# A change to a kernel

A Trainium2 kernel in raw Bass. Each change is traced through the code before it is run; then its result is given, and at the end why.

## The inputs

From the reference program:

~~~python
kernel_name = 'mk_decoder_postln_d1_seqx_r4_3c0ffb'
~~~

The reference program's inputs, by name, type and shape:

~~~text
x: float32 [16, 512, 256]
ctx_512: float32 [16, 64, 128]
L0_attn_pre_norm_w: float32 [256]
L0_attn_in_proj_w: float32 [768, 256]
L0_attn_short_w: float32 [768, 1, 3]
L0_attn_short_b: float32 [768]
L0_attn_log_poles: float32 [256, 16, 1]
L0_attn_residues: float32 [256, 16]
L0_attn_D_skip: float32 [256]
L0_attn_out_proj_w: float32 [256, 256]
L0_attn_post_norm_w: float32 [256]
L0_attn_l1_w: float32 [672, 256]
L0_attn_l2_w: float32 [672, 256]
L0_attn_l3_w: float32 [256, 672]
L0_xattn_Wk: float32 [256, 256]
L0_xattn_bk: float32 [256]
L0_xattn_Wq: float32 [256, 256]
L0_xattn_bq: float32 [256]
L0_xattn_Wv: float32 [256, 256]
L0_xattn_bv: float32 [256]
L0_xattn_Wck: float32 [128, 256]
L0_xattn_bck: float32 [256]
L0_xattn_Wcq: float32 [256, 256]
L0_xattn_bcq: float32 [256]
L0_xattn_Wcv: float32 [128, 256]
L0_xattn_bcv: float32 [256]
L0_xattn_Wp: float32 [256, 256]
L0_xattn_bp: float32 [256]
L0_ffn_U1: float32 [256, 64]
L0_ffn_V1: float32 [64, 1024]
L0_ffn_b1: float32 [1024]
L0_ffn_U2: float32 [1024, 64]
L0_ffn_V2: float32 [64, 256]
L0_ffn_b2: float32 [256]
~~~

## The kernel

This version passes the check below. Parts that the changes do not touch are left out, as marked.

~~~python
import math
from contextlib import ExitStack
import concourse.bass as bass
from concourse import mybir
F32 = mybir.dt.float32
F32R = mybir.dt.float32r
BF16 = mybir.dt.bfloat16
ALU = mybir.AluOpType
ACT = mybir.ActivationFunctionType
AX_X = mybir.AxisListType.X
P = 128
B, T, D = 16, 512, 256
KT = D // P
QT = T // P
S = 16
C = 32
NC = T // C
G = D // 4
# ... lines 19 to 21 left out
RMS_EPS, LN_EPS = 1e-6, 1e-5
H, CL = 16, 64
def wait(eng, sem, value):
    if not isinstance(value, int) or value > 0:
        eng.wait_ge(sem, value)
# ... lines 27 to 34 left out
def over_late(eng, count, step):
    for n in range(4):
        step(n, n % 2)
    with eng.Fori(2, count // 2 - 1, 1) as pair:
        step(2 * pair, 0)
        step(2 * pair + 1, 1)
    for n in (count - 2, count - 1):
        step(n, n % 2)
def is_last(n, count=None):
    return isinstance(n, int) and n == (count or B) - 1
def loads(b, par):
    return 8 * (b - par) + 16
class Names:
    def __init__(self, nc, ctx, tag):
        self.nc, self.ctx, self.tag, self.semaphores = nc, ctx, tag, []
    def sb(self, name, shape, dt=F32, side=None):
        return self.ctx.enter_context(self.nc.sbuf_tensor(f"{self.tag}_{name}", shape, dt, side=side))
    def place(self, name, shape, dt, offset):
        return self.nc.alloc_sbuf_tensor_at(f"{self.tag}_{name}", shape, dt, offset=offset)
    def psum(self, name, shape, dt=F32):
        return self.ctx.enter_context(self.nc.psum_tensor(f"{self.tag}_{name}", shape, dt))
    def sem(self, name):
        self.semaphores.append(self.ctx.enter_context(self.nc.semaphore(f"{self.tag}_{name}")))
        return self.semaphores[-1]
# ... lines 59 to 68 left out
def products3(pe, out, left, right, first=True, last=True):
    n = len(left)
    for k, ((lh, ll), (rh, rl)) in enumerate(zip(left, right)):
        pe.matmul(out, lh, rh, start=first and k == 0, stop=False)
        pe.matmul(out, ll, rh, start=False, stop=False)
        mm = pe.matmul(out, lh, rl, start=False, stop=last and k == n - 1)
    return mm
class Filters:
    def __init__(self, nc, ctx):
# ... lines 78 to 85 left out
        self.h = n.sb("h", [P, KT, 2 * C])
        self.toep = n.sb("toep", [P, G, C])
# ... lines 88 to 91 left out
        self.loads = 16 * (4 + 11)
class GatedWeights:
    def __init__(self, nc, ctx):
        n = Names(nc, ctx, "gw")
        self.ident = n.sb("ident", [P, P], side="right")
        self.wsc = n.sb("wsc", [P, KT], side="right")
        self.wo, self.wg, self.wu, self.wd = (
            [n.sb(f"{name}{i}", shape, F32R, side="right") for i in range(2)]
            for name, shape in (("wo", [P, KT, D]), ("wg", [P, KT, FW]), ("wu", [P, KT, FW]), ("wd", [P, FT, D])))
        self.wt = [n.sb(f"wt{i}", [P, KT, P], F32R, side="right") for i in range(2)]
        self.par_loaded, self.w_high, self.w_low = (n.sem(s) for s in ("par_loaded", "w_high", "w_low"))
        self.w_loaded = [n.sem(f"w_loaded{i}") for i in range(5)]
class Early:
    def __init__(self, nc, ctx, offset):
        n = Names(nc, ctx, "ea")
        self.size = 0
        def place(name, shape, dt=F32):
            at = offset + self.size
            self.size += -(-math.prod(shape[1:]) * (2 if dt == BF16 else 4) // 32) * 32
            return n.place(name, shape, dt, at)
        self.ident = place("ident", [P, P])
        self.heads = place("heads", [P, H // KT])
        self.w_hi = [place(f"w_hi{i}", [P, KT, D], F32R) for i in range(5)]
        self.w_lo = [place(f"w_lo{i}", [P, KT, D], F32R) for i in range(5)]
        self.wc = place("wc", [P, 2, D])
        self.bias = place("bias", [P, 3, KT])
        self.bck = place("bck", [P, KT])
        self.brow = place("brow", [P, 3, D])
        self.xin = place("xin", [P, QT, D])
        self.ctx2 = place("ctx2", [P, 2, CL])
        self.kept = self.size
        self.raw = [place(f"raw{i}", [P, KT, D]) for i in range(5)]
        self.par_loaded, self.w_loaded, self.w_high, self.w_low, self.x_loaded, self.ctx_loaded, self.x1_stored = (
            n.sem(s) for s in ("par_loaded", "w_loaded", "w_high", "w_low", "x_loaded", "ctx_loaded", "x1_stored"))
        self.pars = 6
class FeedWeights:
    RANK, HID = 64, 1024
    def __init__(self, nc, ctx):
        self.n = Names(nc, ctx, "fw")
        self.par_loaded, self.w_high, self.w_low, self.zeroed, self.x2_stored = (
            self.n.sem(s) for s in ("par_loaded", "w_high", "w_low", "zeroed", "x2_stored"))
        self.x_loaded = [self.n.sem(f"x_loaded{i}") for i in range(2)]
    def put(self, offset):
        self.end = offset
        def place(name, shape, dt=F32):
            at = self.end
            self.end += -(-math.prod(shape[1:]) * 4 // 32) * 32
            return self.n.place(name, shape, dt, at)
        self.ident = place("ident", [P, P])
        self.raw_u1 = place("raw_u1", [P, KT, 2, self.RANK])
        self.raw_v1 = place("raw_v1", [P, self.HID])
        self.raw_u2 = place("raw_u2", [P, self.HID // P, self.RANK])
        self.raw_v2 = place("raw_v2", [P, D])
        self.u1 = [place(f"u1{i}", [P, KT, 2 * self.RANK], F32R) for i in range(2)]
        self.v1 = [place(f"v1{i}", [P, self.HID], F32R) for i in range(2)]
        self.v2 = [place(f"v2{i}", [P, D], F32R) for i in range(2)]
        self.bias1 = place("bias1", [P, self.HID // P])
        self.bias2 = place("bias2", [P, D])
        self.xin = [place(f"xin{i}", [P, QT, D]) for i in range(2)]
def project(nc, x, w_in, w_scale, taps, tap_bias, c_ident, xv_all, x2_d,
            f, lp_rows, lp_cols, res_cols, lp_chan, res_chan, skip, c_left, c_ramp, c_lag, c_qmask, c_gmask, c_notfirst,
# ... lines 153 to 160 stand in the diff
        w_raw = n.sb("w_raw", [P, KT, 3 * D])
        w_hi = n.sb("w_hi", [P, KT, 3 * D], F32R)
        w_lo = n.sb("w_lo", [P, KT, 3 * D], F32R)
        wsc = n.sb("wsc", [P, KT])
        tap = n.sb("tap", [P, CT, 3])
        tb = n.sb("tb", [P, CT])
        xin = [n.sb(f"xin{i}", [P, QT, D]) for i in range(2)]
        xn = [n.sb(f"xn{i}", [P, QT, D]) for i in range(2)]
        ss = [n.sb(f"ss{i}", [P, QT]) for i in range(2)]
# ... lines 170 to 186 stand in the diff
        z_ready, tap2_done, tap1_done, tap0_done, gated, chunked = (
            n.sem(s) for s in ("z_ready", "tap2_done", "tap1_done", "tap0_done", "gated", "chunked"))
        side_set, side_added = n.sem("side_set"), n.sem("side_added")
        pool_settled = n.sem("pool_settled")
        ctx.callback(n.clear)
# ... lines 192 to 208 stand in the diff
                                 bass.AP(lp_rows.tensor, q * G * S, [[0, C], [1, G * S]])).then_inc(f.loaded, 16)
                for dst, src in ((f.lc, lp_cols), (f.rc, res_cols), (f.lch, lp_chan), (f.rch, res_chan), (f.dsk, skip),
                                 (f.left, c_left), (f.ramp, c_ramp), (f.lag, c_lag), (f.qmask, c_qmask), (f.gmask, c_gmask),
                                 (f.notfirst, c_notfirst)):
                    sp.dma_start(dst[:], src).then_inc(f.loaded, 16)
            def store_filters():
                sp.wait_ge(f.filt_set, 2 * KT + 1)
                for k in range(KT):
                    sp.dma_start(bass.AP(filt_d.tensor, k * C * 2 * C, [[G * 2 * C, 4], [2 * C, C], [1, 2 * C]]),
                                 f.h[:, k, :]).then_inc(f.filt_out, 16)
# ... lines 219 to 262 stand in the diff
                    act.activation(f.to_end[:], f.lr[:], ACT.Exp, scale=f.left[:, 0:1]).then_inc(f.exp_out, 1)
                    act.activation(f.lam[:], f.lc[:], ACT.Exp, scale=float(C)).then_inc(f.exp_out, 1)
                elif stage == 1:
                    for k in range(KT):
                        act.wait_ge(f.exp_in, k + 1)
                        act.activation(f.hexp[:, k], f.hexp[:, k], ACT.Exp).then_inc(f.exp_out, 1)
# ... lines 269 to 311 stand in the diff
                    for k in range(KT):
                        pool.tensor_tensor(f.hexp[:, k], f.lch[:, k].unsqueeze(1).to_broadcast([P, C, S]),
                                           f.lag[:].unsqueeze(2).to_broadcast([P, C, S]), ALU.mult).then_inc(f.exp_in, 1)
                elif stage == 1:
                    pool.tensor_tensor(f.readout[:], f.lc[:].unsqueeze(2).to_broadcast([P, G // 2, C]),
                                       f.ramp[:].unsqueeze(1).to_broadcast([P, G // 2, C]), ALU.mult).then_inc(f.exp_in, 1)
                elif stage == 2:
                    for k in range(KT):
                        pool.wait_ge(f.exp_out, 3 + k)
                        pool.tensor_tensor(f.hexp[:, k], f.hexp[:, k], f.rch[:, k].unsqueeze(1).to_broadcast([P, C, S]),
                                           ALU.mult).then_inc(f.read_set, 1)
                else:
# ... lines 324 to 366 stand in the diff
            def sum_filters():
                dve.wait_ge(f.filt_set, 1)
                for k in range(KT):
                    dve.wait_ge(f.read_set, k + 1)
# ... lines 371 to 379 stand in the diff
                dve.tensor_scalar(w_raw[:, k, :], w_raw[:, k, :], wsc[:, k:k + 1], None, ALU.mult).then_inc(w_scaled, 1)
            dve.wait_ge(w_scaled, KT)
# ... lines 382 to 416 stand in the diff
    R = 4
    with ExitStack() as ctx:
        n = Names(nc, ctx, "lv")
        enter = [n.sb(f"enter{i}", [P, 2, 4, 2, S]) for i in range(R)]
        inside = [n.sb(f"inside{i}", [P, 2, 4, C]) for i in range(R)]
        leave = [n.sb(f"leave{i}", [P, 2, 4, C]) for i in range(R)]
        carry = [n.sb(f"carry{i}", [P, W]) for i in range(2)]
        state = [n.sb(f"state{i}", [P, W + 1]) for i in range(2)]
        raws = [n.sb("raw_o", [P, KT, D]), n.sb("raw_g", [P, KT, FW]), n.sb("raw_u", [P, KT, FW]), n.sb("raw_t", [P, KT, P]),
                n.sb("raw_d", [P, FT, D])]
        ps_u = [n.psum(f"ps_u{i}", [P, 512]) for i in range(2)]
        ps_y = [[n.psum(f"ps_y{i}{g}", [P, 512]) for g in range(2)] for i in range(2)]
        zeroed, built, carry_set, gathered, scanned, restarted, summed, stored = (
            n.sem(s) for s in ("zeroed", "built", "carry_set", "gathered", "scanned", "restarted", "summed", "stored"))
        block = ctx.enter_context(nc.Block())
        def over_pairs(eng, step):
            for p in range(R):
                step(p, p)
            with eng.Fori(1, NP // R - 1, 1) as turn:
                for i in range(R):
                    step(R * turn + i, i)
            for p in range(NP - R, NP):
                step(p, p % R)
        WEIGHTS = {NP - 4: (0, 1), NP - 3: (2, 3), NP - 2: (4,)}
        weights = (gw.wo, gw.wg, gw.wu, gw.wt, gw.wd)
        @block.sync
        def _(sp):
            for k, w in enumerate((w_out, w_gate, w_up, w_tail, w_down)):
                sp.dma_start(raws[k][:], w).then_inc(gw.w_loaded[k], 16)
            sp.dma_start(gw.ident[:], c_ident).then_inc(gw.par_loaded, 16)
            sp.dma_start(gw.wsc[:], w_scale).then_inc(gw.par_loaded, 16)
        @block.scalar
        def _(act):
            def weight_high(k):
                act.wait_ge(gw.w_loaded[k], 16)
                hi = weights[k][0]
                if k in (1, 2, 3):
                    act.wait_ge(gw.par_loaded, 32)
                    for j in range(KT):
                        act.activation(hi[:, j, :], raws[k][:, j, :], ACT.Copy, scale=gw.wsc[:, j:j + 1]).then_inc(gw.w_high, 1)
                else:
                    act.activation(hi[:], raws[k][:], ACT.Copy).then_inc(gw.w_high, 1)
            def step(p, i):
                act.wait_ge(summed, 2 * p + 2)
                for g in range(2):
                    act.activation(group(xv_all, 2 * p + g),
                                   ps_y[i % 2][g][:, 0:W].rearrange("p (b n) -> p b n", n=NC), ACT.Copy).then_inc(stored, 1)
                if isinstance(p, int):
                    for k in WEIGHTS.get(p, ()):
                        weight_high(k)
            over_pairs(act, step)
        @block.gpsimd
        def _(pool):
# ... lines 470 to 472 left out
            def step(p, i):
                wait(pool, summed, 2 * (p - R + 1))
                diagonal = bass.AP(enter[i][:].tensor, enter[i][:].offset, [enter[i][:].ap[0], [9 * S, 2], [2 * S, 4], [1, S]])
                pool.tensor_tensor(diagonal,
                                   f.to_end[:, bass.ds(2 * p, 2), :].unsqueeze(2).to_broadcast([P, 2, 4, S]),
                                   f.qmask[:].unsqueeze(1).unsqueeze(3).to_broadcast([P, 2, 4, S]), ALU.mult).then_inc(built, 1)
                pool.tensor_tensor(inside[i][:],
                                   f.toep[:, bass.ds(2 * p, 2), :].unsqueeze(2).to_broadcast([P, 2, 4, C]),
                                   f.qmask[:].unsqueeze(1).unsqueeze(3).to_broadcast([P, 2, 4, C]), ALU.mult).then_inc(built, 1)
                pool.tensor_tensor(leave[i][:].rearrange("p g q i -> p (g q) i"),
                                   f.readout[:, bass.ds(p, 1), :].to_broadcast([P, 8, C]),
                                   f.gmask[:].rearrange("p g q -> p (g q)").unsqueeze(2).to_broadcast([P, 8, C]),
                                   ALU.mult).then_inc(built, 1)
            over_pairs(pool, step)
        @block.tensor
        def _(pe):
            def gather(p, i):
                pe.wait_ge(built, 3 * p + 1)
                wait(pe, scanned, p - 1)
                for g in range(2):
                    mm = pe.matmul(ps_u[i % 2][:, 0:W].rearrange("p (b n) -> p b n", n=NC),
                                   enter[i][:, g].rearrange("p q g s -> p (q g s)"),
                                   group(xv_all, 2 * p + g), start=g == 0, stop=g == 1)
                mm.then_inc(gathered, 1)
            gather(0, 0)
            gather(1, 1)
            def step(p, i):
                pe.wait_ge(built, 3 * (p + 1))
                wait(pe, stored, 2 * (p - 1))
                for g in range(2):
                    pe.matmul(ps_y[i % 2][g][:, 0:W].rearrange("p (b n) -> p b n", n=NC), inside[i][:, g].rearrange("p q i -> p (q i)"),
                              group(xv_all, 2 * p + g), start=True, stop=False)
                if not (isinstance(p, int) and p + 2 >= NP):
                    gather(p + 2, (i + 2) % R)
                pe.wait_ge(restarted, p + 1)
                for g in range(2):
                    pe.matmul(ps_y[i % 2][g][:, 0:W], leave[i][:, g].rearrange("p q i -> p (q i)"),
                              state[i % 2][:, 0:W], start=False, stop=True).then_inc(summed, 1)
            over_pairs(pe, step)
        @block.vector
        def _(dve):
            def weight_low(k):
                hi, lo = weights[k]
                dve.wait_ge(gw.w_high, (1, 3, 5, 7, 8)[k])
                if k in (1, 2, 3):
                    for j in range(KT):
                        dve.scalar_tensor_tensor(lo[:, j, :], raws[k][:, j, :], gw.wsc[:, j:j + 1], hi[:, j, :].bitcast(F32),
                                                 ALU.mult, ALU.subtract).then_inc(gw.w_low, 1)
                else:
                    dve.tensor_tensor(lo[:], raws[k][:], hi[:].bitcast(F32), ALU.subtract).then_inc(gw.w_low, 1)
            def step(p, i):
                par = i % 2
                wait(dve, scanned, p - 1)
                dve.tensor_scalar(carry[par][:], f.notfirst[:], f.lam[:, bass.ds(p, 1)], None, ALU.mult).then_inc(carry_set, 1)
# ... lines 527 to 529 left out
                dve.tensor_tensor_scan(state[par][:, 1:W + 1], carry[par][:], ps_u[par][:, 0:W], 0.0,
                                       ALU.mult, ALU.add).then_inc(scanned, 1)
# ... lines 532 to 537 left out
def mlp(nc, x, x2_d, gw, xv_all, x1_d, early, c_ident, c_heads, w_qkcv, w_ctx, w_proj, b_qkc, b_ck, b_rows, ctx_t):
    with ExitStack() as ctx:
        n = Names(nc, ctx, "ml")
        ident, wo, wg, wu, wt, wd = gw.ident, gw.wo, gw.wg, gw.wu, gw.wt, gw.wd
        x2 = n.sb("x2", [P, KT, T])
        xin = n.sb("xin", [P, QT, D])
# ... lines 544 to 557 left out
        ss, ms, rstd, mhalf, lnv, lnr, less, shift = (
            n.sb(s, [P, QT]) for s in ("ss", "ms", "rstd", "mhalf", "lnv", "lnr", "less", "shift"))
        bn, mv = n.sb("bn", [P, QT, 6]), n.sb("mv", [P, QT, 2])
        ps_o = n.psum("ps_o", [P, QT, D])
        ps_t = n.psum("ps_t", [P, KT, T])
# ... lines 563 to 565 left out
        x2_loaded, x_loaded, y_fetched = (n.sem(s) for s in ("x2_loaded", "x_loaded", "y_fetched"))
        unchunked, gated, y2_high, y2_low, out_ready, y1_set = (
            n.sem(s) for s in ("unchunked", "gated", "y2_high", "y2_low", "out_ready", "y1_set"))
        squared, ms_set, rstd_set, normed, turned, high_set, low_set, xy_set = (
            n.sem(s) for s in ("squared", "ms_set", "rstd_set", "normed", "turned", "high_set", "low_set", "xy_set"))
# ... lines 571 to 582 left out
        def _(sp):
            def load_x2(b):
                wait(sp, unchunked, KT * b)
                sp.dma_start(turned_y[:].rearrange("p g n -> p (g n)"),
                             xv_all[:, bass.ds(b, 1)].rearrange("p o g n -> p (o g n)")).then_inc(y_fetched, 16)
                wait(sp, gated, b)
                sp.dma_start(x2[:], x2_d[bass.ds(b, 1)].rearrange("o p k t -> (o p) k t")).then_inc(x2_loaded, 16)
            def load_x(b):
                wait(sp, xy_set, b)
                sp.dma_start(xin[:], x[bass.ds(b, 1)].rearrange("o (q p) d -> p (o q) d", p=P)).then_inc(x_loaded, 16)
            def store(b):
                sp.wait_ge(x1_set, QT * (b + 1))
                sp.dma_start(x1_d[bass.ds(b, 1)].rearrange("o p q d -> (o p) q d"), r[:]).then_inc(x1_stored, 16)
            def load_early():
# ... lines 597 to 600 left out
                sp.dma_start(early.xin[:], x1_d[0:1].rearrange("o p q d -> (o p) q d")).then_inc(early.x_loaded, 16)
                for dst, src in ((early.ident, c_ident), (early.heads, c_heads), (early.wc, w_ctx), (early.bias, b_qkc),
                                 (early.bck, b_ck)):
                    sp.dma_start(dst[:], src).then_inc(early.par_loaded, 16)
# ... lines 605 to 612 left out
            def step(b, par):
                if not (isinstance(b, int) and b + 2 >= B):
                    load_x2(b + 2)
                    load_x(b + 2)
                if not (isinstance(b, int) and b == 0):
                    store(b - 1)
                if isinstance(b, int) and b == B - 2:
                    load_early()
# ... lines 621 to 623 left out
        def _(act):
# ... lines 625 to 631 left out
            def squares(b):
                act.wait_ge(y1_set, b + 1)
                wait(act, turned, b)
                for q in range(QT):
                    act.activation(yn[:, q, :], y1[:, q, :], ACT.Square, accum_out=ss[:, q:q + 1]).then_inc(squared, 1)
            def high(b, par):
                act.wait_ge(turned, b + 1)
                wait(act, fed, FT * (b - 1))
                act.activation(t_hi[par][:], ps_t[:], ACT.Copy).then_inc(high_set, 1)
# ... lines 641 to 647 left out
            def norm(b):
                act.wait_ge(rstd_set, b + 1)
                for q in range(QT):
                    act.activation(yn[:, q, :], y1[:, q, :], ACT.Copy, scale=rstd[:, q:q + 1]).then_inc(normed, 1)
            def layernorm(b):
                act.wait_ge(lnr_set, 2 * b + 2)
                for q in range(QT):
                    act.activation(r[:, q, :], r[:, q, :], ACT.Identity, bias=shift[:, q:q + 1],
                                   scale=lnr[:, q:q + 1]).then_inc(x1_set, 1)
# ... lines 657 to 684 left out
        def _(pool):
# ... lines 686 to 691 left out
            def root(b):
                pool.wait_ge(squared, QT * (b + 1))
                settle(pool, pool_settled)
                pool.tensor_scalar(ms[:], ss[:], 1.0 / D, RMS_EPS, ALU.mult, ALU.add).then_inc(ms_set, 1)
                pool.wait_ge(ms_set, b + 1)
                wait(pool, normed, QT * b)
                pool.tensor_tensor(rstd[:], ms[:], mhalf[:], ALU.pow).then_inc(rstd_set, 1)
# ... lines 699 to 717 left out
            def step(b, par):
                for k in range(FT):
                    pool.wait_ge(m_high, FT * b + k + 1)
                    pool.tensor_tensor(m_lo[slot(k, par)][rows(k), :], m[k % 2][rows(k), :],
                                       m_hi[slot(k, par)][rows(k), :].bitcast(F32), ALU.subtract).then_inc(m_low, 1)
                    if k == 0 and not is_last(b):
                        root(b + 1)
                    if k == 1 and not is_last(b):
                        residual(b + 1, 1 - par)
                    if k == 2 and not (isinstance(b, int) and b + 2 >= B):
                        y2_rest(b + 2)
                    if k == 3 and not (isinstance(b, int) and b == 0):
                        ln_root(b - 1)
# ... lines 731 to 733 left out
        def _(pe):
# ... lines 735 to 737 left out
            def out_product(b):
                pe.wait_ge(y2_low, b + 1)
                wait(pe, r_set, b - 2)
                for q in range(QT):
                    toks = slice(q * P, (q + 1) * P)
                    mm = products3(pe, ps_o[:, q, :], [(y2_hi[:, k, toks], y2_lo[:, k, toks]) for k in range(KT)],
                                   [(wo[0][:, k, :], wo[1][:, k, :]) for k in range(KT)])
                mm.then_inc(out_ready, 1)
            def turn(b):
                pe.wait_ge(normed, QT * (b + 1))
                wait(pe, low_set, b)
                for k in range(KT):
                    for q in range(QT):
                        mm = pe.transpose(ps_t[:, k, q * P:(q + 1) * P], yn[:, q, k * P:(k + 1) * P], ident[:])
                mm.then_inc(turned, 1)
            def down(b, par):
                pe.wait_ge(m_low, FT * (b + 1))
                pe.wait_ge(y1_set, B if isinstance(b, int) and b + 3 > B else b + 3)
                for q in range(QT):
                    toks = slice(q * P, (q + 1) * P)
                    mm = products3(pe, ps_o[:, q, :],
# ... lines 759 to 763 left out
            def step(b, par):
                pe.wait_ge(low_set, b + 1)
                for k in range(FT):
                    wait(pe, prod_done, FT * b + k - 1)
                    right = [(t_hi[par][:, j, :], t_lo[par][:, j, :]) for j in range(KT)]
                    if k < FT - 1:
                        cols = slice(k * P, (k + 1) * P)
                        products3(pe, ps_g[k % 2][:], [(wg[0][:, j, cols], wg[1][:, j, cols]) for j in range(KT)], right)
                        mm = products3(pe, ps_u[k % 2][:], [(wu[0][:, j, cols], wu[1][:, j, cols]) for j in range(KT)], right)
                    else:
                        mm = products3(pe, ps_g[k % 2][:], [(wt[0][:, j, :], wt[1][:, j, :]) for j in range(KT)], right)
# ... lines 775 to 784 left out
        def _(dve):
# ... lines 786 to 803 left out
            def low(b, par):
                dve.wait_ge(high_set, b + 1)
                dve.tensor_tensor(t_lo[par][:], ps_t[:], t_hi[par][:].bitcast(F32), ALU.subtract).then_inc(low_set, 1)
# ... lines 807 to 844 left out
HD, CC = 16, 128
HE = H // KT
ROWS = 6 * HD
VW = 32
SCALE = float(HD) ** -0.5
HG = 4
# ... lines 851 to 860 left out
RING = 8
# ... lines 862 to 866 left out
BANKS = 3
BANK = {j: p % BANKS for p, j in enumerate(JOBS)}
# ... lines 869 to 875 left out
ON_BANK = {kind: [[j for j in jobs if BANK[j] == i] for i in range(BANKS)] for kind, jobs in MEMBERS.items()}
# ... lines 877 to 881 left out
def attend(nc, x1_d, ctx_t, early, parts_d, x2_d,
           fw, c_ident_f, w_u1, w_v1, b1, w_u2, w_v2, b2):
    with ExitStack() as ctx:
        n = Names(nc, ctx, "at")
        n.sb("early", [P, early.kept // 4])
        ident, heads, w_hi, w_lo, wc = early.ident, early.heads, early.w_hi, early.w_lo, early.wc
        bias, bck, brow, xin, ctx2 = early.bias, early.bck, early.brow, early.xin, early.ctx2
        ident16, mask16, ones = n.sb("ident16", [P, P], BF16), n.sb("mask16", [P, HG, P], BF16), n.sb("ones", [P, 64], BF16)
        x_hi, x_lo = n.sb("x_hi", [P, KT, T], F32R), n.sb("x_lo", [P, KT, T], F32R)
# ... lines 891 to 916 left out
        mhalf, lnv, lnr = (n.sb(s, [P, QT]) for s in ("mhalf", "lnv", "lnr"))
# ... lines 918 to 922 left out
        par_loaded, w_low, x_loaded, ctx_loaded = early.par_loaded, early.w_low, early.x_loaded, early.ctx_loaded
        const_set, ones_set, ones_made, keys_set = (n.sem(s) for s in ("const_set", "ones_set", "ones_made", "keys_set"))
        res_loaded, x2_stored = n.sem("res_loaded"), fw.x2_stored
# ... lines 926 to 947 left out
        def clear(job, b):
            i, kind = BANK[job], CLASS[job]
            own = ON_BANK[kind][i]
# ... lines 951 to 1046 left out
        def _(pe):
# ... lines 1048 to 1051 left out
            def cleared(names, name, b):
                for i in range(BANKS):
                    own = [j for j in names if BANK[j] == i]
                    if own:
                        pe.wait_ge(*clear(own[-1], b))
            def job(name, b, npar):
                kind, i = name[0], int(name[1]) if name[1].isdigit() else 0
                bank = ps_j[BANK[name]]
                everything = slice(0, T)
                if kind == "t":
                    pe.wait_ge(x_loaded, 16 * (b + 1))
                    for q in range(QT):
                        mm = pe.transpose(bank[:, q * P:(q + 1) * P], xin[:, q, i * P:(i + 1) * P], ident[:])
                elif name in ("kc", "vc"):
                    pe.wait_ge(ctx_loaded, 32 * (b + 1))
                    if name == "kc":
                        for k in range(KT):
                            mm = pe.matmul(bank[:, k * CL:(k + 1) * CL], wc[:, 0, k * P:(k + 1) * P], ctx2[:, 0, :],
                                           start=True, stop=True)
                    else:
                        mm = pe.matmul(bank[:, 0:D], ctx2[:].rearrange("p a s -> p (a s)"), wc[:, 1, :], start=True, stop=True)
                elif kind in "qkc":
                    w = "qkc".index(kind)
                    cleared(["t0", "t1"], name, b)
                    mm = products3(pe, bank[:], pairs(w_hi[w], w_lo[w], slice(i * P, (i + 1) * P)), pairs(x_hi, x_lo, everything))
                elif kind == "v":
                    for q in (2 * i, 2 * i + 1):
                        mm = products3(pe, bank[:, (q % 2) * D:(q % 2 + 1) * D], pairs(x_hi, x_lo, slice(q * P, (q + 1) * P)),
                                       pairs(w_hi[3], w_lo[3], slice(0, D)))
                elif kind == "s":
# ... lines 1082 to 1085 left out
                    mm = products3(pe, bank[:], [(cq_hi[:, k, toks], cq_lo[:, k, toks])],
                                   [(km_hi[:, k].rearrange("p e s -> p (e s)"), km_lo[:, k].rearrange("p e s -> p (e s)"))])
                elif kind == "n":
                    pe.wait_ge(maxed, NS * b + NS_G * (i + 1))
                    mm = pe.transpose(bank[0:H, 0:P], mneg[:, i].rearrange("p h q -> p (h q)"), ident[:])
                elif kind == "w":
                    k, own = i // QT, slice(i % QT * P, (i % QT + 1) * P)
                    cleared([f"s{QT * k + q}" for q in range(QT)], name, b)
                    for q in range(QT):
                        mm = pe.transpose(bank[:, q * P:(q + 1) * P], sd[q][:, own], ident[:])
                elif kind == "o":
# ... lines 1097 to 1099 left out
                    for a in range(2):
                        mm = pe.matmul(bank[a * 2 * VW:(a + 1) * 2 * VW, :], valc[:, 2 * i + a].rearrange("p a v -> p (a v)"),
# ... lines 1102 to 1464 left out
RANK, HID = 64, 1024
HT = HID // P
def ffn(nc, x2_d, fw, out):
    RING = 4
    with ExitStack() as ctx:
        n = Names(nc, ctx, "ff")
        ident, raw_u2, u1, v1, v2, bias1, bias2, xin = fw.ident, fw.raw_u2, fw.u1, fw.v1, fw.v2, fw.bias1, fw.bias2, fw.xin
        xb = [n.sb(f"xb{i}", [P, QT, D]) for i in range(2)]
        x_hi = [n.sb(f"x_hi{i}", [P, KT, T], F32R) for i in range(2)]
        x_lo = [n.sb(f"x_lo{i}", [P, KT, T], F32R) for i in range(2)]
# ... lines 1475 to 1480 left out
        mhalf = n.sb("mhalf", [P, QT])
# ... lines 1482 to 1485 left out
        ps_t = n.psum("ps_t", [P, T])
# ... lines 1487 to 1489 left out
        par_loaded, x_loaded, const_set = fw.par_loaded, fw.x_loaded, n.sem("const_set")
        stored = [n.sem(f"stored{i}") for i in range(2)]
        turned, high_set, low_set, xb_set, p_ready, p_high, p_split = (
            n.sem(s) for s in ("turned", "high_set", "low_set", "xb_set", "p_ready", "p_high", "p_split"))
# ... lines 1494 to 1501 left out
            def load(b, par):
                wait(sp, turned, KT * (b - 1))
                wait(sp, xb_set, b - 1)
                sp.dma_start(xin[par][:], x2_d[bass.ds(b, 1)].rearrange("o p q d -> (o p) q d")).then_inc(x_loaded[par], 16)
            def store(b, par):
                sp.wait_ge(out_set, QT * (b + 1))
                sp.dma_start(out[bass.ds(b, 1)].rearrange("o (q p) d -> p (o q) d", p=P), r[par][:]).then_inc(stored[par], 16)
            sp.wait_ge(fw.x2_stored, 16 * B)
            def step(b, par):
                if not (isinstance(b, int) and b + 2 >= B):
                    load(b + 2, par)
                if not (isinstance(b, int) and b == 0):
                    store(b - 1, 1 - par)
# ... lines 1515 to 1523 left out
            def turn(b, par, k):
                pe.wait_ge(x_loaded[par], loads(b, par))
                if k == 0:
                    wait(pe, p_split, b)
                else:
                    pe.wait_ge(low_set, KT * b + 1)
                for q in range(QT):
                    mm = pe.transpose(ps_t[:, q * P:(q + 1) * P], xin[par][:, q, k * P:(k + 1) * P], ident[:])
                mm.then_inc(turned, 1)
# ... lines 1533 to 1588 left out
            def high(b, par, k):
                act.wait_ge(turned, KT * b + k + 1)
                wait(act, p_ready, b - 1)
                act.activation(x_hi[par][:, k, :], ps_t[:], ACT.Copy).then_inc(high_set, 1)
# ... lines 1593 to 1644 left out
            def step(b, par):
                if not (isinstance(b, int) and b == 0):
                    ln_root(b - 1, 1 - par)
                if not is_last(b):
                    residual(b + 1, 1 - par)
# ... lines 1650 to 1653 left out
            def low(b, par, k):
                dve.wait_ge(high_set, KT * b + k + 1)
                dve.tensor_tensor(x_lo[par][:, k, :], ps_t[:], x_hi[par][:, k, :].bitcast(F32), ALU.subtract).then_inc(low_set, 1)
# ... lines 1657 to 1703 left out
def decoder_layer(nc, a, out):
# ... lines 1705 to 1710 left out
    x2_d = scratch("x2_d", (B, P, QT, D))
    with ExitStack() as outer:
        early = Early(nc, outer, -(-nc.sbuf_base // 32) * 32)
        with nc.sbuf_tensor("xv_all", [P, B, G, NC], F32) as xv_all:
# ... lines 1715 to 1738 left out
    gate, up, down = (get(f"L0_attn_l{i}_w").T for i in (1, 2, 3))
# ... lines 1740 to 1802 left out
~~~

## The check

Each version is built for the chip and then run in the instruction-level simulator with its race detector on. The run must end, and the outputs must be finite and agree with the reference within bounds. A version can fail by a data race, a semaphore race, a deadlock, NaN or inf, wrong values, a read of memory that it has not written, or a refusal by the build. The simulator fills memory that was never written with NaN and refuses most reads of bytes that still belong to an earlier tile.

## Change 1, to the kernel above

~~~diff
--- before.py
+++ after.py
@@ -153,8 +153,9 @@
             filt_d):
     CT = 3 * KT
     ORDER = [2, 4, 3, 5, 0, 1]
-    SIDE = 4
-    DONE = [1, 2, 3, 4, 6, 5]
+    SIDES = [4, 5]
+    BANKS = 3
+    NPAIR = B // 2
     with ExitStack() as ctx:
         n = Names(nc, ctx, "pj")
         ident = n.sb("ident", [P, P])
@@ -170,17 +171,17 @@
         ms = [n.sb(f"ms{i}", [P, QT]) for i in range(2)]
         rstd = [n.sb(f"rstd{i}", [P, QT]) for i in range(2)]
         mhalf = n.sb("mhalf", [P, QT])
-        x_hi = [n.sb(f"x_hi{i}", [P, KT, T], F32R) for i in range(2)]
-        x_lo = [n.sb(f"x_lo{i}", [P, KT, T], F32R) for i in range(2)]
-        zc = [n.sb(f"zc{i}", [P, CT, T]) for i in range(2)]
-        xv = [n.sb(f"xv{i}", [P, KT, T]) for i in range(1)] * 2
-        side = [n.sb(f"side{i}", [P, T]) for i in range(2)]
+        x_hi = [n.sb(f"x_hi{i}", [P, KT, 2, T], F32R) for i in range(2)]
+        x_lo = [n.sb(f"x_lo{i}", [P, KT, 2, T], F32R) for i in range(2)]
+        zc = n.sb("zc", [P, CT, 2, T])
+        xv = n.sb("xv", [P, KT, 2, T])
+        side = [n.sb(f"side{i}", [P, 2, T]) for i in range(len(SIDES))]
         turned_xv = [n.sb(f"turned_xv{i}", [P, G, NC]) for i in range(2)]
         ps_t = n.psum("ps_t", [P, KT, T])
-        ps_z = [n.psum(f"ps_z{i}", [P, T]) for i in range(CT)]
+        ps_z = [n.psum(f"ps_z{i}", [P, 2, T]) for i in range(BANKS)]
         par_loaded, w_loaded, w_scaled, w_high, w_split = (n.sem(s) for s in ("par_loaded", "w_loaded", "w_scaled", "w_high", "w_split"))
         x_loaded = [n.sem(f"x_loaded{i}") for i in range(2)]
-        x2_stored = [n.sem(f"x2_stored{i}") for i in range(2)]
+        x2_stored = n.sem("x2_stored")
         placed = [n.sem(f"placed{i}") for i in range(2)]
         const_set, squared, ms_set, rstd_set, normed, turned, high_set, low_set = (
             n.sem(s) for s in ("const_set", "squared", "ms_set", "rstd_set", "normed", "turned", "high_set", "low_set"))
@@ -192,17 +193,17 @@
         block = ctx.enter_context(nc.Block())
         @block.sync
         def _(sp):
-            def load(b, par):
+            def load(b):
                 wait(sp, normed, QT * (b - 1))
-                sp.dma_start(xin[par][:],
-                             x[bass.ds(b, 1)].rearrange("o (q p) d -> p (o q) d", p=P)).then_inc(x_loaded[par], 16)
-            def store(b, par):
-                sp.wait_ge(tap0_done, CT * (b + 1))
-                sp.dma_start(x2_d[bass.ds(b, 1)].rearrange("o p k t -> (o p) k t"),
-                             zc[par][:, 0:KT, :]).then_inc(x2_stored[par], 16)
-                sp.wait_ge(chunked, KT * (b + 1))
-                sp.dma_start(xv_all[:, bass.ds(b, 1)].rearrange("p o g n -> p (o g n)"),
-                             turned_xv[par][:].rearrange("p g n -> p (g n)")).then_inc(placed[par], 16)
+                sp.dma_start(xin[b % 2][:], x[b:b + 1].rearrange("o (q p) d -> p (o q) d", p=P)).then_inc(x_loaded[b % 2], 16)
+            def store_gate(p):
+                sp.wait_ge(side_added, len(SIDES) * (p + 1))
+                for j in range(2):
+                    sp.dma_start(x2_d[2 * p + j:2 * p + j + 1].rearrange("o p k t -> (o p) k t"), zc[:, 0:KT, j, :]).then_inc(x2_stored, 16)
+            def place(b):
+                sp.wait_ge(chunked, 2 * KT * (b // 2) + KT * 2 - 1 + b % 2)
+                sp.dma_start(xv_all[:, b:b + 1].rearrange("p o g n -> p (o g n)"),
+                             turned_xv[b % 2][:].rearrange("p g n -> p (g n)")).then_inc(placed[b % 2], 16)
             def load_filters():
                 for q in range(4):
                     sp.dma_start(f.lr[q * C:(q + 1) * C].rearrange("p g s -> p (g s)"),
@@ -219,44 +220,47 @@
             def place_filters(first, last):
                 for j in range(first, last):
                     sp.dma_start(f.toep[j::C], bass.AP(filt_d.tensor, C - j, [[G * 2 * C, 4], [2 * C, G], [1, C]])).then_inc(f.filt_in, 16)
-            load(0, 0)
+            load(0)
             sp.dma_start(w_raw[:], w_in).then_inc(w_loaded, 16)
             sp.dma_start(ident[:], c_ident).then_inc(par_loaded, 16)
             sp.dma_start(wsc[:], w_scale).then_inc(par_loaded, 16)
             sp.dma_start(tap[:], taps).then_inc(par_loaded, 16)
             sp.dma_start(tb[:], tap_bias).then_inc(par_loaded, 16)
-            load(1, 1)
+            load(1)
             load_filters()
-            for b in range(B):
-                if b + 2 < B:
-                    load(b + 2, b % 2)
-                if b == 4:
+            for p in range(NPAIR):
+                if p + 1 < NPAIR:
+                    load(2 * p + 2)
+                    load(2 * p + 3)
+                if p == 2:
                     store_filters()
-                if b == 5:
+                if p == 3:
                     sp.wait_ge(f.filt_out, 16 * KT)
-                if b >= 5:
-                    place_filters(3 * (b - 5), min(C, 3 * (b - 4)))
-                store(b, b % 2)
+                if p >= 3:
+                    place_filters(7 * (p - 3), min(C, 7 * (p - 2)))
+                place(2 * p)
+                place(2 * p + 1)
+                store_gate(p)
+            sp.wait_ge(x2_stored, 16 * B)
             for i in range(2):
-                sp.wait_ge(x2_stored[i], 16 * (B // 2))
-                sp.wait_ge(placed[i], 16 * (B // 2))
+                sp.wait_ge(placed[i], 16 * NPAIR)
             sp.wait_ge(f.filt_in, 16 * C)
         @block.scalar
         def _(act):
-            def squares(b, par):
-                act.wait_ge(x_loaded[par], loads(b, par))
+            def squares(b):
+                act.wait_ge(x_loaded[b % 2], 16 * (b // 2 + 1))
                 wait(act, turned, b - 1)
                 for q in range(QT):
-                    act.activation(xn[par][:, q, :], xin[par][:, q, :], ACT.Square,
-                                   accum_out=ss[par][:, q:q + 1]).then_inc(squared, 1)
-            def norm(b, par):
+                    act.activation(xn[b % 2][:, q, :], xin[b % 2][:, q, :], ACT.Square,
+                                   accum_out=ss[b % 2][:, q:q + 1]).then_inc(squared, 1)
+            def norm(b):
                 act.wait_ge(rstd_set, b + 1)
                 for q in range(QT):
-                    act.activation(xn[par][:, q, :], xin[par][:, q, :], ACT.Copy, scale=rstd[par][:, q:q + 1]).then_inc(normed, 1)
-            def high(b, par):
+                    act.activation(xn[b % 2][:, q, :], xin[b % 2][:, q, :], ACT.Copy, scale=rstd[b % 2][:, q:q + 1]).then_inc(normed, 1)
+            def high(b):
                 act.wait_ge(turned, b + 1)
-                wait(act, z_ready, CT * (b - 1))
-                act.activation(x_hi[par][:], ps_t[:], ACT.Copy).then_inc(high_set, 1)
+                wait(act, z_ready, CT * (b // 2 - 1))
+                act.activation(x_hi[b // 2 % 2][:, :, b % 2, :], ps_t[:], ACT.Copy).then_inc(high_set, 1)
             def exponents(stage):
                 if stage == 0:
                     act.wait_ge(f.loaded, f.loads)
@@ -269,43 +273,50 @@
                 else:
                     act.wait_ge(f.exp_in, KT + 1)
                     act.activation(f.readout[:], f.readout[:], ACT.Exp).then_inc(f.exp_out, 1)
-            squares(0, 0)
-            norm(0, 0)
-            high(0, 0)
+            for b in range(2):
+                squares(b)
+                norm(b)
+                high(b)
             act.wait_ge(par_loaded, 64)
-            def step(b, par):
-                last = is_last(b)
-                if not last:
-                    squares(b + 1, 1 - par)
+            for p in range(NPAIR):
+                more = p + 1 < NPAIR
+                if more:
+                    squares(2 * p + 2)
                 for k, ct in enumerate(ORDER):
-                    act.wait_ge(z_ready, CT * b + k + 1)
+                    bank = ps_z[(CT * p + k) % BANKS]
+                    act.wait_ge(z_ready, CT * p + k + 1)
                     if ct < KT:
-                        wait(act, x2_stored[par], loads(b, par) - 16)
+                        wait(act, x2_stored, 32 * p)
                     else:
-                        wait(act, gated, KT * (b - 1))
-                    act.activation(zc[par][:, ct, :], ps_z[ct][:], ACT.Identity, bias=tb[:, ct:ct + 1],
+                        wait(act, gated, KT * (p - 1) + k // 2 + 1)
+                    act.activation(zc[:, ct], bank[:], ACT.Identity, bias=tb[:, ct:ct + 1],
                                    scale=tap[:, ct, 2:3]).then_inc(tap2_done, 1)
-                    if k == SIDE:
-                        wait(act, side_added, b - 1)
-                        act.activation(side[par][:], ps_z[ct][:], ACT.Copy, scale=tap[:, ct, 1:2]).then_inc(side_set, 1)
-                    if k == 1 and not last:
-                        norm(b + 1, 1 - par)
-                    if k == 3 and not last:
-                        high(b + 1, 1 - par)
-                if isinstance(b, int) and b < 3:
-                    exponents(b)
-            over_late(act, B, step)
+                    if k in SIDES:
+                        i = SIDES.index(k)
+                        wait(act, side_added, len(SIDES) * (p - 1) + i + 1)
+                        act.activation(side[i][:], bank[:], ACT.Copy, scale=tap[:, ct, 1:2]).then_inc(side_set, 1)
+                    if more and k == 0:
+                        norm(2 * p + 2)
+                    if more and k == 1:
+                        squares(2 * p + 3)
+                    if more and k == 2:
+                        high(2 * p + 2)
+                        norm(2 * p + 3)
+                    if more and k == 4:
+                        high(2 * p + 3)
+                    if k in (2, 5) and 2 * p + k // 4 < 3:
+                        exponents(2 * p + k // 4)
         @block.gpsimd
         def _(pool):
             pool.memset(mhalf[:], -0.5).then_inc(const_set, 1)
             pool.wait_ge(const_set, 1)
-            def root(b, par):
+            def root(b):
                 pool.wait_ge(squared, QT * (b + 1))
                 settle(pool, pool_settled)
-                pool.tensor_scalar(ms[par][:], ss[par][:], 1.0 / D, RMS_EPS, ALU.mult, ALU.add).then_inc(ms_set, 1)
+                pool.tensor_scalar(ms[b % 2][:], ss[b % 2][:], 1.0 / D, RMS_EPS, ALU.mult, ALU.add).then_inc(ms_set, 1)
                 pool.wait_ge(ms_set, b + 1)
                 wait(pool, normed, QT * (b - 1))
-                pool.tensor_tensor(rstd[par][:], ms[par][:], mhalf[:], ALU.pow).then_inc(rstd_set, 1)
+                pool.tensor_tensor(rstd[b % 2][:], ms[b % 2][:], mhalf[:], ALU.pow).then_inc(rstd_set, 1)
             def prepare_filters(stage):
                 if stage == 0:
                     pool.wait_ge(f.loaded, f.loads)
@@ -324,43 +335,59 @@
                     pool.wait_ge(f.exp_out, 5)
                     pool.tensor_tensor(f.readout[:], f.readout[:], f.rc[:].unsqueeze(2).to_broadcast([P, G // 2, C]),
                                        ALU.mult).then_inc(f.read_set, 1)
-            root(0, 0)
-            def step(b, par):
-                if not is_last(b):
-                    root(b + 1, 1 - par)
-                for k in range(KT):
-                    pool.wait_ge(tap0_done, CT * b + 2 * k + 2)
-                    wait(pool, chunked, KT * (b - 1) + k + 1)
-                    pool.tensor_tensor(xv[par][:, k, :], zc[par][:, KT + k, :], zc[par][:, 2 * KT + k, :],
-                                       ALU.mult).then_inc(gated, 1)
-                pool.wait_ge(side_set, b + 1)
-                ct = ORDER[SIDE]
-                pool.tensor_tensor(zc[par][:, ct, 1:T], zc[par][:, ct, 1:T], side[par][:, 0:T - 1], ALU.add).then_inc(side_added, 1)
-                if isinstance(b, int) and b < 4:
-                    prepare_filters(b)
-            over_late(pool, B, step)
+            root(0)
+            root(1)
+            def gate(p, k):
+                pool.wait_ge(tap0_done, CT * p + 2 * k + 2)
+                wait(pool, chunked, 2 * KT * (p - 1) + 2 * (k + 1))
+                pool.tensor_tensor(xv[:, k], zc[:, KT + k], zc[:, 2 * KT + k], ALU.mult).then_inc(gated, 1)
+            def add_side(p, i):
+                pool.wait_ge(side_set, len(SIDES) * p + i + 1)
+                pool.wait_ge(tap0_done, CT * p + SIDES[i] + 1)
+                ct = ORDER[SIDES[i]]
+                pool.tensor_tensor(zc[:, ct, :, 1:T], zc[:, ct, :, 1:T], side[i][:, :, 0:T - 1], ALU.add).then_inc(side_added, 1)
+            for p in range(NPAIR):
+                if p + 1 < NPAIR:
+                    root(2 * p + 2)
+                    root(2 * p + 3)
+                gate(p, 0)
+                if p < 2:
+                    prepare_filters(2 * p)
+                gate(p, 1)
+                add_side(p, 0)
+                add_side(p, 1)
+                if p < 2:
+                    prepare_filters(2 * p + 1)
         @block.tensor
         def _(pe):
             pe.wait_ge(par_loaded, 64)
-            def turn(b, par):
+            def turn(b):
                 pe.wait_ge(normed, QT * (b + 1))
                 wait(pe, low_set, b)
                 for k in range(KT):
                     for q in range(QT):
-                        mm = pe.transpose(ps_t[:, k, q * P:(q + 1) * P], xn[par][:, q, k * P:(k + 1) * P], ident[:])
+                        mm = pe.transpose(ps_t[:, k, q * P:(q + 1) * P], xn[b % 2][:, q, k * P:(k + 1) * P], ident[:])
                 mm.then_inc(turned, 1)
-            turn(0, 0)
+            turn(0)
+            turn(1)
             pe.wait_ge(w_split, 1)
-            def step(b, par):
-                pe.wait_ge(low_set, b + 1)
+            for p in range(NPAIR):
+                par = p % 2
                 for k, ct in enumerate(ORDER):
-                    wait(pe, tap0_done, CT * (b - 1) + DONE[k])
                     cols = slice(ct * P, (ct + 1) * P)
-                    products3(pe, ps_z[ct][:], [(w_hi[:, j, cols], w_lo[:, j, cols]) for j in range(KT)],
-                              [(x_hi[par][:, j, :], x_lo[par][:, j, :]) for j in range(KT)]).then_inc(z_ready, 1)
-                    if k == 2 and not is_last(b):
-                        turn(b + 1, 1 - par)
-            over_late(pe, B, step)
+                    past = CT * p + k - BANKS
+                    if past >= 0:
+                        pe.wait_ge(tap0_done, past + 1)
+                        if past % CT in SIDES:
+                            pe.wait_ge(side_set, len(SIDES) * (past // CT) + SIDES.index(past % CT) + 1)
+                    for j in range(2):
+                        if k == 0:
+                            pe.wait_ge(low_set, 2 * p + j + 1)
+                        mm = products3(pe, ps_z[(CT * p + k) % BANKS][:, j, :], [(w_hi[:, i, cols], w_lo[:, i, cols]) for i in range(KT)],
+                                       [(x_hi[par][:, i, j, :], x_lo[par][:, i, j, :]) for i in range(KT)])
+                    mm.then_inc(z_ready, 1)
+                    if p + 1 < NPAIR and k in (1, 3):
+                        turn(2 * p + 2 + k // 2)
         @block.vector
         def _(dve):
             dve.memset(f.h[:], 0.0).then_inc(f.filt_set, 1)
@@ -371,9 +398,10 @@
                     dve.tensor_reduce(f.h[:, k, C:2 * C], f.hexp[:, k], AX_X, ALU.add).then_inc(f.filt_set, 1)
                     dve.wait_ge(f.filt_set, 2 * k + 2)
                     dve.tensor_tensor(f.h[:, k, C:C + 1], f.h[:, k, C:C + 1], f.dsk[:, k:k + 1], ALU.add).then_inc(f.filt_set, 1)
-            def low(b, par):
+            def low(b):
                 dve.wait_ge(high_set, b + 1)
-                dve.tensor_tensor(x_lo[par][:], ps_t[:], x_hi[par][:].bitcast(F32), ALU.subtract).then_inc(low_set, 1)
+                own = b // 2 % 2
+                dve.tensor_tensor(x_lo[own][:, :, b % 2, :], ps_t[:], x_hi[own][:, :, b % 2, :].bitcast(F32), ALU.subtract).then_inc(low_set, 1)
             dve.wait_ge(w_loaded, 16)
             dve.wait_ge(par_loaded, 64)
             for k in range(KT):
@@ -382,35 +410,37 @@
             dve.tensor_copy(w_hi[:], w_raw[:]).then_inc(w_high, 1)
             dve.wait_ge(w_high, 1)
             dve.tensor_tensor(w_lo[:], w_raw[:], w_hi[:].bitcast(F32), ALU.subtract).then_inc(w_split, 1)
-            low(0, 0)
-            def step(b, par):
-                last = is_last(b)
-                def chunk(k):
-                    if k == 0:
-                        wait(dve, placed[par], loads(b, par) - 16)
-                    dve.wait_ge(gated, KT * b + k + 1)
-                    dst = turned_xv[par][:, k * C:(k + 1) * C, :].rearrange("p c n -> p n c")
-                    dve.transpose(dst, xv[par][:, k, :].rearrange("p (n c) -> p n c", c=C)).then_inc(chunked, 1)
-                def tap0(ct):
-                    dve.scalar_tensor_tensor(zc[par][:, ct, 2:T], ps_z[ct][:, 0:T - 2], tap[:, ct, 0:1],
-                                             zc[par][:, ct, 2:T], ALU.mult, ALU.add).then_inc(tap0_done, 1)
-                direct = [k for k in range(CT) if k != SIDE]
-                for n, k in enumerate(direct):
-                    ct = ORDER[k]
-                    dve.wait_ge(tap2_done, CT * b + k + 1)
-                    dve.scalar_tensor_tensor(zc[par][:, ct, 1:T], ps_z[ct][:, 0:T - 1], tap[:, ct, 1:2],
-                                             zc[par][:, ct, 1:T], ALU.mult, ALU.add).then_inc(tap1_done, 1)
-                    dve.wait_ge(tap1_done, len(direct) * b + n + 1)
-                    tap0(ct)
-                    if k == 3 and not last:
-                        low(b + 1, 1 - par)
-                chunk(0)
-                chunk(1)
-                dve.wait_ge(side_added, b + 1)
-                tap0(ORDER[SIDE])
-                if isinstance(b, int) and b == 3:
+            low(0)
+            low(1)
+            def chunk(p, k):
+                if k == 0:
+                    for i in range(2):
+                        wait(dve, placed[i], 16 * p)
+                dve.wait_ge(gated, KT * p + k + 1)
+                for j in range(2):
+                    dst = turned_xv[j][:, k * C:(k + 1) * C, :].rearrange("p c n -> p n c")
+                    dve.transpose(dst, xv[:, k, j, :].rearrange("p (n c) -> p n c", c=C)).then_inc(chunked, 1)
+            direct = [k for k in range(CT) if k not in SIDES]
+            for p in range(NPAIR):
+                more = p + 1 < NPAIR
+                for k, ct in enumerate(ORDER):
+                    bank = ps_z[(CT * p + k) % BANKS]
+                    dve.wait_ge(tap2_done, CT * p + k + 1)
+                    if k in direct:
+                        dve.scalar_tensor_tensor(zc[:, ct, :, 1:T], bank[:, :, 0:T - 1], tap[:, ct, 1:2],
+                                                 zc[:, ct, :, 1:T], ALU.mult, ALU.add).then_inc(tap1_done, 1)
+                        dve.wait_ge(tap1_done, len(direct) * p + direct.index(k) + 1)
+                    dve.scalar_tensor_tensor(zc[:, ct, :, 2:T], bank[:, :, 0:T - 2], tap[:, ct, 0:1],
+                                             zc[:, ct, :, 2:T], ALU.mult, ALU.add).then_inc(tap0_done, 1)
+                    if more and k == 2:
+                        low(2 * p + 2)
+                    if more and k == 4:
+                        low(2 * p + 3)
+                    if k == 3:
+                        chunk(p, 0)
+                chunk(p, 1)
+                if p == 1:
                     sum_filters()
-            over_late(dve, B, step)
 def longconv(nc, f, xv_all, gw, w_out, w_gate, w_up, w_tail, w_down, w_scale, c_ident):
     NP = G // 2
     W = B * NC
~~~

### Trace

1. The hunks in order.
 - Constants: `SIDE`/`DONE` go; `SIDES=[4,5]`, `BANKS=3`, `NPAIR=8` arrive.
 - Buffers: `x_hi/x_lo` become [P,KT,2,T], two each; `zc` one [P,6,2,T]; `xv` one [P,2,2,T]; `side` two [P,2,T]; `ps_z` three [P,2,T]; `x2_stored` a single semaphore.
 - Sync: `load`, `store_gate`, `place`; toep loads 7 per pair.
 - Scalar: pair loop, `high` into half `b % 2`, two side copies per pair.
 - Pool: `gate`, `add_side`. Tensor: three banks in rotation. Vector: `chunk` at k=3 and after the loop, `tap0` for every k.

2. Space. PSUM: `ps_t` is 2·512·4 = 4096 bytes, each `ps_z` 4096, in all 16384, exactly the 16 KiB the Trainium skill's PSUM page gives. Before it was 4096 + 6·2048 = 16384. SBUF per partition: x_hi/x_lo from 4·4096 to 4·8192 (+16384); zc from 2·12288 to 24576 (0); xv 4096 to 8192 (+4096); side 2·2048 to 2·4096 (+4096). Growth is 24576 bytes. Visible sizes: w_raw, w_hi, w_lo 3·6144 = 18432; xin 8192; xn 8192; x_hi/x_lo 32768; zc 24576; xv 8192; side 8192; turned_xv 2·64·16·4 = 8192; ident 512. That is about 117 KB. `xv_all` is 16·64·16·4 = 65536. Sum about 183 KB. Filters: h 2·64·4 = 512, toep 64·32·4 = 8192, readout 32·32·4 = 4096, hexp 2·32·16·4 = 4096, lr and to_end 64·16·4 = 4096 each, lc/rc small; about 26 KB plus notfirst (up to 1 KB). Total about 210 KB decimal, against about 208 KiB = 212992 bytes. This is close, so bytes are due.

3. Space in bytes. 18432+8192+8192+32768+24576+8192+8192+8192+512 = 117248. Small: wsc 8, tap 72, tb 24, ss, ms, rstd 6·16, mhalf 16; with 32-byte padding about 32·10 = 320. Sum 117568. xv_all 65536: 183104. Filters: h 512, toep 8192, lr 4096, to_end 4096, hexp 4096, readout 4096 = 25088; sum 208192. Others: lc, rc [P,32] 256 bytes at 128 each; lam 128; lch, rch [P,2,16] 256; dsk 8, left 4, ramp 128, lag 128, qmask 16, gmask 32, notfirst W = 256 floats 1024: about 2000. Sum about 210200, under about 212,800 by about 2.6 KB. The Filters lines are partly left out, and the base left by the builder is unseen. Gated weights carry `side="right"`, but their construction lies in left-out lines; wo..wd could be resident only from the long convolution on, for before the change they would need: wo 4096, wg/wu at least 2·KT·FW·4 and so on, doubled. `longconv` itself holds carry, raws and enter. Whether anything else is live during `project` is not printed; the visible sum fits.

4. Matmul outputs. Does a matmul cross a bank? `ps_z[...][:, j, :]` is 512 fp32, 2048 bytes, one bank each. Each `products3` starts with `start` at its own bank, so j=1 does not clear j=0. Scalar reads `bank[:]`, two banks in one instruction of 1024 elements, and the skill's errata page allows several PSUM banks per read instruction. `ps_t` was already read so.

5. Bank reuse. Use index u = 6p+k, bank u%3. At u=3, PE waits `tap0_done >= 1`; at u=7 past=4, it waits `tap0_done >= 5` and `side_set >= 1`. Vector's `tap0` now runs for k in order 0..5, so tap0_done = u+1 names use u. Tap2 and tap1 are before tap0 through `tap2_done` and `tap1_done`. The side copy is covered by `side_set`. At p=1,k=2: past=5, waits side_set >= 2. Fine.

6. Vector against scalar on a bank. Side k: scalar does tap2 (inc), then the side copy reads the same bank, while vector waits only `tap2_done >= CT*p+k+1` and then does `tap0` from `bank[:, :, 0:T-2]`. For k=4, p=0: scalar issues tap2 (tap2_done=5), then `wait(act, side_added, 2*(0-1)+0+1 = -1)` skipped, then `act.activation(side[0][:], bank[:], ...)` reads ps_z[1]. Vector on tap2_done=5 issues `scalar_tensor_tensor` reading ps_z[1]. Nothing waits on `side_set` in the vector program. Two engines then read one bank × quadrant together.

7. Does the earlier kernel keep these apart? There vector reached `tap0(ORDER[SIDE])` only after `dve.wait_ge(side_added, b + 1)`, and Pool's add waited `side_set`; so the side copy ended before vector read the bank. The new vector loop has lost that wait: `side_added` is no longer waited on by vector at all. Pool's `add_side` waits both `side_set` and `tap0_done`, which orders zc but not the bank reads. No other path orders them: the `tap2_done` increment precedes the side copy on scalar, and vector's k=4 wait needs only that. The skill's PSUM page states that ScalarE read with VectorE read on one bank × quadrant raises `PSUM_COLLISION`, reads against reads included. Whether the simulator's detector reports a read-read pair is the open point; the stated check names a PSUM bank conflict among data races only in the question.

8. Does anything similar exist among tap2 reads and others? Direct k: vector waits tap2_done before tap1, and scalar does not read that bank again. `ps_t`: scalar `high` after `turned`, vector `low` after `high_set`, PE after `low_set`. Ordered. So the side pair is the only concurrent one.

9. zc and xv hazards. Scalar rewrites zc[:,2] (k=0,p=1) after `gated >= 2*0+1`; ct 2 and 4 are k=0,1 and gate 0 reads KT+0=2 and 4. k=2,3 → gated 2, ct 3 and 5. Right. ct 0,1 wait `x2_stored >= 32p`: both stores of every earlier pair. Gate waits tap0_done 6p+2 and 6p+4, right. `xv` rewrite: `chunked >= 4(p-1)+2(k+1)`; chunked counts 2 per k. Right. `side[i]` reuse: side_added >= 2(p-1)+i+1, right.
 `place(b)`: p=0 gives 3 and 4, transposes for j=0,k=1 is the third and j=1 the fourth. Right. `turned_xv` reuse: placed[i] >= 16p, right.
 `side_added` on zc columns 1:T follows tap0, and store waits 2(p+1). Right.

10. Other counts. `high(b)` waits `z_ready >= 6(b//2-1)`; b=4 writes x_hi[0] after 6, pair 0 done. Right. `low` writes x_lo after high_set, ordered behind. `xn` square b+1 waits turned ≥ b−1, right. `x_loaded` 16(b//2+1), right. Load of b+2 waits normed QT(b+1); the preceding squares are ordered by norm through rstd.

11. Deadlock. p=0, scalar k=0: norm(2) needs root(2), which Pool issues first after squares(2). k=1: squares(3) waits turned 2. k=2: high(2) waits turned 3: PE turn(2) after k=1, needs normed 12 from norm(2) at k=0. norm(3) needs root(3), whose `normed >= 8` is met. k=4: high(3) needs turned 4 after PE k=3, with low_set 3 from vector k=2, after tap0 of k=2. PE k=3 needs tap0_done 1. Sync p=0: load(2) waits normed 4. Exponents at p=0,k=2: stage 0 waits f.loaded, queued early; at k=5 stage 1 needs exp_in 1,2 from `prepare_filters(0)`. Stage 2 at p=1,k=2 needs exp_in 3 from `prepare_filters(1)`, which Pool runs at the end of p=0 after both add_sides; those need only p=0 work. `prepare_filters(2)` at p=1 between gates needs exp_out 3,4 from stage 1. Stage 3 needs exp_out 5, from scalar p=1,k=2. No cycle. Vector `chunk(p,0)` at k=3 waits gated 1: gate 0 needs tap0_done 2. Fine. `store_filters` at p=2 needs sum_filters at vector p=1. Toep at p=3..7: 7·5 = 35, min 32. Complete.

12. Weighing. Counts, slots and space close as far as printed. The sole fault is scalar's side copy against vector's `tap0` on the same ps_z bank, unordered at the first pair's k=4 as soon as `tap2_done` reaches 5, and repeated at k=5. Scalar issues the copy right behind the increment while vector may have its wait just satisfied, so overlap is likely on any schedule in which vector keeps up. Values would stay right in a simulator, so the only failure is a bank conflict reported as a race. The forecast is that conflict, with a remaining chance that read against read goes unreported.

Verdict before the run: it fails with a data race (chance of passing: 32 in 100).

### Result

The version failed with a data race.

~~~text
PsumBankConflict: PSUM bank conflict (core 0): DVE READ(pj_ps_z1) and the earlier Activation READ(pj_ps_z1) both use PSUM bank 4, partitions 0-31, and nothing orders them: the earlier instruction is Activation instruction #43 and engine DVE is only synchronized with Activation instructions through #42.
Prior Instruction I-285 : ACT Activation out=[dt.float32@pj_side0_set:[[1024, 128], [1, 1024]]] in=[dt.float32@pj_ps_z1_set:[[1024, 128], [1, 1024]], 0, dt.float32@pj_tap_set+1:[[18, 128], [1, 1]], 0] func=ActivationFunctionType.Copy  update:S[pj_side_set]++1
Current Instruction I-1672 : DVE TensorScalarPtr wait:S[pj_tap2_done]>=5 out=[dt.float32@pj_zc_set+2:[[6144, 128], [512, 2], [1, 510]]] in=[dt.float32@pj_ps_z1_set:[[1024, 128], [512, 2], [1, 510]], dt.float32@pj_tap_set:[[18, 128], [1, 1]], dt.float32@pj_zc_set+2:[[6144, 128], [512, 2], [1, 510]]] op0=AluOpType.mult reverse0=False op1=AluOpType.add reverse1=False apply_transpose=False is_tensor_scalar_addr=False is_scalar_tensor_tensor=True is_tensor_tensor_scan=False negate_second_output=False  update:S[pj_tap0_done]++1
~~~

## Trying a fix

Steps 6 and 7 found this fault. Activation instruction #43, I-285, is the first side copy from `pj_ps_z1`. DVE's I-1672 waits only `pj_tap2_done` >= 5, an increment from #42, so the vector `tap0` needs a wait on `side_set` for both indices in `SIDES`.

~~~diff
--- before.py
+++ after.py
@@ -431,4 +431,6 @@
                                                  zc[:, ct, :, 1:T], ALU.mult, ALU.add).then_inc(tap1_done, 1)
                         dve.wait_ge(tap1_done, len(direct) * p + direct.index(k) + 1)
+                    else:
+                        dve.wait_ge(side_set, len(SIDES) * p + SIDES.index(k) + 1)
                     dve.scalar_tensor_tensor(zc[:, ct, :, 2:T], bank[:, :, 0:T - 2], tap[:, ct, 0:1],
                                              zc[:, ct, :, 2:T], ALU.mult, ALU.add).then_inc(tap0_done, 1)
~~~

At k=4 and k=5 the vector read now follows the copies counted 2p+1 and 2p+2. Each copy needs only the previous pair's `side_added`, whose Pool add follows that pair's `tap0`, so no cycle forms. No buffer grows. The banks in rotation otherwise stay ordered by `tap0_done`. The remaining risk is a later fault hidden by this early stop, perhaps in filter timing or partly unprinted code; the recounted waits make that the smaller prospect. Chance of passing: 88 in 100.

The patched version passed the check.

The pass confirms that the conflict is gone and that no further fault stops the check; the patched version was not run on a chip. The wait cures the fault and gives up only the overlap of the side copy with `tap0`. The forecast's "needs only the previous pair's `side_added`" is false: the copy is also queued behind tap2's `z_ready` and `x2_stored` waits. TensorE's `side_set` wait is now redundant.

## Why change 1 failed

The Trainium skill's PSUM page decides the case: ScalarE and VectorE may not access one bank × quadrant together, reads against reads included. Before the change, `dve.wait_ge(side_added, b + 1)` stood ahead of `tap0(ORDER[SIDE])`, and Pool's add had waited `side_set`.

That page reports an error status and mostly wrong data for colliding readers, so a run on a chip would be expected to go wrong if the two overlap (not run).

The trace in hindsight. The forecast before the first run was right. Step 6 decided it, and step 7 correctly named the lost `side_added` wait.

Step 10 is false at "`xn` square b+1 waits turned ≥ b−1": `squares(b)` waits b − 1, so `squares(b + 1)` waits b, which the reuse of `xn` needs. Step 11's "squares(3) waits turned 2" has it right.

The space sum of step 3 used some Filters shapes from left-out lines, and step 12's "Values would stay right in a simulator" was a guess. Step 7's last clause is not borne out by the printed check, which never names a PSUM bank conflict. The result settles the open point of that step: the checker does report a read against a read. The patched version, with the same buffers, settles the space doubt.

To carry over. When a rework removes a wait that stood before one engine's read of a PSUM bank, check every later access to that bank by the other engine, and not just the instruction whose semaphore is waited on: ScalarE and VectorE reads of one bank × quadrant need ordering too.
